# A change to a kernel

A Trainium2 kernel in raw Bass. Each change is traced through the code before it is run; then its result is given, and at the end why.

## The inputs

From the reference program:

~~~python
kernel_name = 'mk_adaln_d1_jaxref_r4_5ee368'
~~~

The reference program's inputs, by name, type and shape:

~~~text
L0_attn_x: float32 [4, 512, 512]
L0_attn_wq: float32 [512, 3072]
L0_attn_wkv_a: float32 [512, 192]
L0_attn_wkv_b: float32 [128, 4096]
L0_attn_wo: float32 [2048, 512]
L0_ffn_wa: float32 [512, 16]
L0_ffn_rg: float32 [16, 512, 256]
L0_ffn_rgb: float32 [16, 256]
L0_ffn_rw1: float32 [16, 512, 256]
L0_ffn_rb1: float32 [16, 256]
L0_ffn_rw2: float32 [16, 256, 512]
L0_ffn_rb2: float32 [16, 512]
L0_ffn_sg: float32 [2, 512, 256]
L0_ffn_sgb: float32 [2, 256]
L0_ffn_sw1: float32 [2, 512, 256]
L0_ffn_sb1: float32 [2, 256]
L0_ffn_sw2: float32 [2, 256, 512]
L0_ffn_sb2: float32 [2, 512]
L0_c: float32 [4, 512]
L0_wmod: float32 [512, 3072]
~~~

## The kernel

This version passes the check below. Parts that the changes do not touch are left out, as marked.

~~~python
from contextlib import ExitStack
import numpy as np
import concourse.bass as bass
from concourse import mybir
ALU = mybir.AluOpType
ACT = mybir.ActivationFunctionType
AX = mybir.AxisListType
F32 = mybir.dt.float32
F32R = mybir.dt.float32r
BF16 = mybir.dt.bfloat16
I32 = mybir.dt.int32
U32 = mybir.dt.uint32
B, S, D = 4, 512, 512
H, NOPE, ROPE, VD, LORA = 16, 128, 64, 128, 128
E, SH, F = 16, 2, 256
P = 128
DC = D // P
FC = F // P
TB = S // P
NT = B * TB
# ... lines 21 to 25 left out
TOP = 2
PB = P
NBLK = (B * S * TOP - E) // PB + E
NE = E + SH
VECS = 6
class Chain:
    def __init__(self, eng, sem, base=0):
        self.eng, self.sem, self.base, self.n = eng, sem, base, 0
    def after(self, ins):
        ins.then_inc(self.sem, 1)
        self.wait()
    def wait(self):
        self.n += 1
        self.eng.wait_ge(self.sem, self.base + self.n)
class Kernel:
# ... lines 41 to 45 left out
        self.mod_d = d("mod_d", [B, VECS * D], F32)
# ... lines 47 to 63 left out
    def ps(self, name, shape, dt, ctx):
        return ctx.enter_context(self.nc.psum_tensor(name, shape, dt))
    def sem(self, name):
        self.sems.append(self.nc.alloc_semaphore(name=name))
        return self.sems[-1]
# ... lines 69 to 73 left out
def split3(nc, out, pairs):
    last = None
    for n, (sh, sl, mh, ml) in enumerate(pairs):
        nc.tensor.matmul(out, sh, mh, start=n == 0, stop=False)
        nc.tensor.matmul(out, sh, ml, start=False, stop=False)
        last = nc.tensor.matmul(out, sl, mh, start=False, stop=n == len(pairs) - 1)
    return last
class Front:
# ... lines 82 to 93 left out
    def stats(self, nc, dve, b, x, seen):
        ch = Chain(dve, self.dch, b * (2 * TB))
# ... lines 96 to 99 left out
        dve.wait_ge(ch.sem, ch.base + ch.n)
        dve.sem_inc(self.step_v, 1)
# ... lines 102 to 104 left out
        dve.wait_ge(ch.sem, ch.base + ch.n)
# ... lines 106 to 114 left out
class Batch:
# ... lines 116 to 128 left out
        self.K = K
# ... lines 130 to 135 left out
    def raw(self, sp, b, e, q, shared):
# ... lines 137 to 141 left out
        for n, src in enumerate((ins["L0_ffn_" + g_][one, row, :], ins["L0_ffn_" + w_][one, row, :],
                                 ins["L0_ffn_" + d_][one, f_, o:o + D // 2])):
            sp.dma_start(self.rw[:, b, n * F:(n + 1) * F], src.rearrange("a p f -> (a p) f")).then_inc(self.raw_in[b], 16)
# ... lines 145 to 166 left out
def stage_front(K, N, X, A, W, modcol):
    nc = K.nc
    NQ = H * ROPE
    NC = LORA + ROPE
# ... lines 171 to 173 left out
    FEW = B - 1
# ... lines 175 to 180 left out
    with ExitStack() as ctx:
# ... lines 182 to 209 left out
        h_hi, h_full, h_lo = K.sem("p_h_hi"), K.sem("p_h_full"), K.sem("p_h_lo")
# ... lines 211 to 228 left out
        def sync(sp):
            def load_x(b):
                sp.dma_start(xs[b % 2][:, :, :], K.ins["L0_attn_x"][batch(b)].rearrange("(t p) n -> p t n", p=P)).then_inc(X.x_in[b % 2], 16)
# ... lines 232 to 249 left out
            def store_h(b):
                sp.wait_ge(h_hi, b * DC + DC)
                sp.wait_ge(h_lo, b * DC + DC)
# ... lines 253 to 266 left out
            def store_mod(v):
                sp.wait_ge(mod_ok, v - 1)
                sp.dma_start(K.mod_d[:, v * D:(v + 1) * D], W.mrow[:, v % 2]).then_inc(mod_out[v % 2], 16)
# ... lines 270 to 282 left out
            sp.dma_start(N.rows[:, :, :], K.ins["c_rope"].rearrange("a p n -> p a n")).then_inc(t_in, 16)
# ... lines 284 to 352 left out
        def scalar(act):
# ... lines 354 to 365 left out
            def take(h):
                act.wait_ge(tr, h + 1)
                nc.scalar.activation(W.wqT[:, :], pw, ACT.Copy).then_inc(ev, 1)
                nc.scalar.activation(W.kvT[:, :], pm[:, 0:KVD], ACT.Copy).then_inc(ev, 1)
# ... lines 370 to 389 left out
            for u in range(2):
                act.sem_inc(out_h[u], 16)
                act.sem_inc(out_q[u], 16)
            act.sem_inc(out_k, KST)
            act.sem_inc(out_c, 16)
# ... lines 395 to 398 left out
            for e in range(2):
                part = wcst[:, :, LORA + e:NC:2]
                for i in range(2):
                    o = P + (e * 2 + i) * HALF
                    nc.scalar.activation(wc[:, :, 0, o:o + HALF], part, ACT.Copy).then_inc(w_hi, 1)
# ... lines 404 to 439 left out
        def vector(dve):
# ... lines 441 to 448 left out
            def h_whole_low(b, c):
                v = b % 2
                dve.wait_ge(h_hi, b * DC + c + 1)
                nc.vector.tensor_scalar(hf[:, c % 2], px[:, c % 2], mc[:, v, 1, c:c + 1], mc[:, v, 0, c:c + 1],
                                        ALU.mult, ALU.add).then_inc(h_full, 1)
                dve.wait_ge(h_full, b * DC + c + 1)
                nc.vector.tensor_tensor(hT[v][:, c, 1], hf[:, c % 2], hT[v][:, c, 0].bitcast(F32), ALU.subtract).then_inc(h_lo, 1)
            def low(h):
# ... lines 457 to 461 left out
            def mod_row(v):
# ... lines 463 to 477 left out
                dve.sem_inc(mod_ok, 1)
# ... lines 479 to 481 left out
            def rope_key(b):
# ... lines 483 to 486 left out
                nc.vector.tensor_tensor(qc[0:ROPE, 1, 0], pc[ROPE:P, 1], tab[ROPE:P, 3], ALU.mult).then_inc(k_rd, 1)
# ... lines 488 to 496 left out
            def rotate(b, g):
                dve.wait_ge(qp, b * NG + g + 1)
                dve.wait_ge(rot, b * NG + g + 1)
                src = pq[:, g % 2 if b == FEW else 0]
# ... lines 501 to 503 left out
            dve.sem_inc(q_rd, 2)
            for credit in (r_lo, k_rd, rot):
                dve.sem_inc(credit, 1)
            dve.wait_ge(silu, 1)
            nc.vector.tensor_tensor(csg, csg, cs, ALU.mult).then_inc(silu, 1)
# ... lines 509 to 516 left out
            for e in range(2):
                part = wcst[:, :, LORA + e:NC:2]
# ... lines 519 to 563 left out
        def tensor(pe):
# ... lines 565 to 636 left out
            for b in range(FEW):
                pe.wait_ge(h_lo, b * DC + DC)
# ... lines 639 to 660 left out
            pe.wait_ge(h_lo, b * DC + DC)
# ... lines 662 to 672 left out
class SecondNorm:
    def __init__(self, K, ctx):
        self.K = K
# ... lines 676 to 680 left out
        self.rows = sb("n_rows", [P, 4, D], F32)
        self.b2 = sb("n_b2", [P, D], F32)
# ... lines 683 to 693 left out
    def prepare(self, pool):
        nc, ins = self.K.nc, self.K.ins["L0_ffn_sb2"]
        self.chain = Chain(pool, self.pch)
        nc.gpsimd.memset(self.acc[:, :, :], 0.0).then_inc(self.acc_used, 1)
        self.chain.after(nc.gpsimd.memset(self.half[:, :], -0.5))
        for e in range(SH):
            pool.dma_start(self.t[:, e], ins[e:e + 1, :].broadcast_to([P, D])).then_inc(self.loaded, 16)
        pool.wait_ge(self.loaded, 16 * SH)
        self.chain.after(nc.gpsimd.tensor_tensor(self.b2[:, :], self.t[:, 0], self.t[:, 1], ALU.add))
    def load(self, pool, b):
        K = self.K
        pool.dma_start(self.x[:, :, :], K.ins["L0_attn_x"][b].rearrange("(t p) n -> p t n", p=P)).then_inc(self.loaded, 16)
        pool.dma_start(self.rows[:, :, :].rearrange("p v n -> p (v n)"),
                       K.mod_d[b:b + 1, 2 * D:6 * D].broadcast_to([P, 4 * D])).then_inc(self.loaded, 16)
    def steps(self, pool, b):
        K, nc, tt = self.K, self.K.nc, self.K.nc.gpsimd.tensor_tensor
        ch = self.chain
        x, t, h = self.x, self.t, self.h
        def tiles(out, a, b_, op, sem):
            for i in range(TB):
                ins = tt(out[:, i:i + 1], a[:, i:i + 1], b_(i), op)
                if sem is ch.sem:
                    ins.then_inc(sem, 1)
                    ch.n += 1
            if sem is ch.sem:
                pool.wait_ge(ch.sem, ch.base + ch.n)
# ... lines 720 to 723 left out
        tiles(t, self.acc, row(0), ALU.mult, ch.sem)
# ... lines 725 to 728 left out
        for i in range(TB):
            nc.gpsimd.tensor_scalar(self.h[:, i], self.x[:, i], self.mv[:, i, 0:1], self.rs[:, i:i + 1],
                                    ALU.subtract, ALU.mult).then_inc(ch.sem, 1)
            ch.n += 1
        pool.wait_ge(ch.sem, ch.base + ch.n)
        tiles(h, h, row(2), ALU.mult, ch.sem)
        tiles(h, h, row(1), ALU.add, ch.sem)
        pool.dma_start(K.h2_d[b * S:(b + 1) * S].rearrange("(t p) n -> p t n", p=P), h[:, :, :]).then_inc(self.h2_out, 16)
        tiles(t, h, lambda i: self.b2[:, :].unsqueeze(1).broadcast_to([P, 1, D]), ALU.add, ch.sem)
        tiles(t, t, row(3), ALU.mult, ch.sem)
        tiles(x, x, tile_of(t), ALU.add, ch.sem)
    def last_share(self, dve, i):
        if i == 0:
            dve.wait_ge(self.loaded, 16 * SH + 32 * B)
        self.K.nc.vector.tensor_tensor(self.acc[:, i], self.acc[:, i], self.rows[:, 0], ALU.mult)
    def last_sums(self, dve, freed):
# ... lines 745 to 747 left out
        dve.sem_inc(freed, 1)
    def last_stats(self, i):
        self.K.nc.vector.bn_stats(self.st[:, i], self.x[:, i]).then_inc(self.dch, 1)
    def last_var(self, dve):
        dve.wait_ge(self.dch, 2 * TB)
        dve.sem_inc(self.step, 1)
# ... lines 754 to 760 left out
    def last_scaled(self, dve, h):
        dve.wait_ge(self.rstd_ok, 1)
        for i in range(TB):
            self.K.nc.vector.tensor_scalar(h[:, i], self.x[:, i], self.mv[:, i, 0:1], self.rs[:, i:i + 1],
                                           ALU.subtract, ALU.mult).then_inc(self.dch, 1)
    def last_modulated(self, dve, h, v, op, n, done=None):
        for i in range(TB):
            dve.wait_ge(self.dch, n * TB + i + 1)
            ins = self.K.nc.vector.tensor_tensor(h[:, i], h[:, i], self.rows[:, v], op).then_inc(self.dch, 1)
# ... lines 770 to 787 stand in the diff
        self.K.nc.vector.bn_stats(self.st[:, i], self.x[:, i]).then_inc(self.dch, 1)
    def stats(self, dve, n):
        nc = self.K.nc
        dve.wait_ge(self.dch, n * (2 * TB) + TB)
        dve.sem_inc(self.step, 1)
# ... lines 793 to 796 left out
def stage_attention(K, N, X, A, front, rotated, mask_z):
# ... lines 798 to 804 left out
    with ExitStack() as ctx:
# ... lines 806 to 881 left out
        with nc.Block() as block:
# ... lines 883 to 952 left out
            def _(pool):
# ... lines 954 to 972 left out
                pool.sem_inc(landed_h, 1)
                pool.wait_ge(b_in[1], 32)
                pool.sem_inc(landed, 1)
                for b in range(1, B):
# ... lines 977 to 983 left out
                    pool.sem_inc(landed_c, 1)
                    if b + 1 < B:
                        pool.wait_ge(h_in[(b + 1) % 2], 16 * (b // 2 + 1))
                        pool.sem_inc(landed_h, 1)
                        pool.wait_ge(b_in[(b + 1) % 2], 32 * (b // 2 + 1))
                        pool.sem_inc(landed, 1)
                    pool.wait_ge(ac, b * (PAIRS * TB) + TB)
                    pool.wait_ge(N.loaded, 16 * SH + 32 * b)
# ... lines 992 to 997 left out
                pool.wait_ge(N.loaded, 16 * SH + 32 * B)
            @block.scalar
            def _(act):
# ... lines 1001 to 1017 left out
                def p_high(g):
                    for k, (src, dst, _) in enumerate(groups):
                        act.wait_ge(pt, g * 3 + k + 1)
                        nc.scalar.activation(pT[:, 0, dst], src, ACT.Copy).then_inc(p_hi, 1)
# ... lines 1022 to 1044 left out
                for b in range(2):
                    act.sem_inc(ws_out[b], 32)
# ... lines 1047 to 1051 left out
            def _(dve):
                dve.sem_inc(p_lo, 1)
                front_vector(dve)
                for landed_ in (landed_h, landed, landed_c):
                    dve.sem_inc(landed_, 1)
                dve.sem_inc(o_lo, 1)
                dve.sem_inc(ac, TB)
                dve.wait_ge(mask_z, 2)
                def softmax(g, between):
                    for i in range(TB):
                        dve.wait_ge(sc, g * 4 + max(i + 1, 2))
                        dve.sem_inc(step_d, 1)
# ... lines 1064 to 1070 left out
                def q_low(g):
                    dve.wait_ge(q_hi, g + 1)
                    nc.vector.scalar_tensor_tensor(out=qT[:, 1], in0=psX[:, :], scalar=SCALE, in1=qT[:, 0].bitcast(F32),
                                                   op0=ALU.mult, op1=ALU.subtract).then_inc(q_lo, 1)
# ... lines 1075 to 1077 left out
                def p_low(g):
                    for k, (src, dst, _) in enumerate(groups):
                        dve.wait_ge(p_hi, g * 3 + k + 1)
                        nc.vector.tensor_tensor(pT[:, 1, dst], src, pT[:, 0, dst].bitcast(F32), ALU.subtract).then_inc(p_lo, 1)
# ... lines 1082 to 1084 left out
                def add_out(n, t, src=psZ[:, :]):
# ... lines 1086 to 1089 left out
                    nc.vector.tensor_tensor(acc[:, t], src, acc[:, t], ALU.add).then_inc(ac, 1)
# ... lines 1091 to 1121 left out
            def _(pe):
# ... lines 1123 to 1189 left out
                pe.sem_inc(ot, 1)
# ... lines 1191 to 1196 left out
def stage_ffn(K, N, w1):
    nc = K.nc
    NU = SH * FC
    LAST = B - 1
    RS = 3
    XS = 4
    NA = 8
    NG = 8
    NS = E + E * E + NBLK + P
    NK = NBLK + 1
    JL = NBLK // XS
    with ExitStack() as ctx:
        sb = lambda n, s, d, c=ctx: K.sb(n, s, d, c)
        w2 = sb("s_w2", [P, SH, FC, 2, D], F32R)
# ... lines 1211 to 1213 left out
        yT = ring2[:, 1:RS].rearrange("p r f s n -> p (r f) s n")
# ... lines 1215 to 1217 left out
        gbr = sb("s_gb", [P, D], F32)
# ... lines 1219 to 1222 left out
            hx = sb("s_hx", [P, 2, TB, D], F32, own)
# ... lines 1224 to 1243 left out
        nb, first, base = sb("s_nb", [P, E], F32), sb("s_first", [P, E], F32), sb("s_base", [P, E], F32)
        bef = sb("s_bef", [P, 2, NBLK], F32)
        bt = N.acc
        h3 = N.h
# ... lines 1248 to 1253 left out
        tt = free[:, 5 * NT * E:5 * NT * E + E * E].rearrange("p (e f) -> p e f", f=E)
# ... lines 1255 to 1258 left out
        rk, low, high = (by_tile(flat_of(n)) for n in range(3))
        rki = by_tile(flat_of(3)).bitcast(I32)
        own = flat_of(4)
        ids = flat_of(5)[:, 0:NT]
        hots = free[:, NT * E:3 * NT * E].rearrange("p (n e) -> p n e", e=E)
        prod = free[:, 3 * NT * E:5 * NT * E].rearrange("p (n e) -> p n e", e=E)
        spots = hx[:, :, :, :].rearrange("p s t n -> p (s t n)").bitcast(F32R).rearrange("p (m n) -> p m n", n=P)
        takes = ring2[:, 0].rearrange("p f s n -> p (f s n)")[:, 0:TOP * NT * NK].rearrange("p (m n) -> p m n", n=NK)
# ... lines 1267 to 1270 left out
        before = small[:, E:E + E * E].rearrange("p (e f) -> p e f", f=E)
        blk, blk1 = (small[:, E + E * E:E + E * E + n] for n in (NBLK, NK))
        line = small[:, NS - P:NS]
        gb4 = N.h
# ... lines 1275 to 1278 left out
        early, end_ = slice(0, LAST * TB), slice(LAST * TB, NT)
        pg = K.ps("s_pg", [P, 2, 2, S], F32, ctx)
        po = K.ps("s_po", [P, 2, D], F32, ctx)
        px = K.ps("s_px", [P, S], F32, ctx)
        pl = K.ps("s_pl", [P, S], F32, ctx)
        pr, pn = pl[:, NT * E:2 * NT * E], pl[:, 0:E]
        py = pl[:, 0:FC * PB]
        pgf = pg[:, :, :, :].rearrange("p a b n -> p (a b) n")
        final = {LAST: [po[:, 0], po[:, 1], px[:, :], pl[:, :]], 2: [pg[:, 0, 0], pg[:, 0, 1], pg[:, 1, 0], pg[:, 1, 1]]}
        sem = lambda n: K.sem("s_" + n)
        many = lambda n, c: [K.sem(f"s_{n}{i}") for i in range(c)]
        hx_in, sw1_in, sw2_in, wa_in = many("hx_in", 2), [K.shared_in, sem("sw1_in1")], many("sw2_in", SH), sem("wa_in")
        gb_in, bt_in, bt_out, c_in, br_in = sem("gb_in"), sem("bt_in"), sem("bt_out"), sem("c_in"), sem("br_in")
        h3_ok, acc_free, base3 = sem("h3_ok"), sem("acc_free"), sem("base3")
        bias_t, bias_ok, wa_hi, wa_ok = sem("bias_t"), sem("bias_ok"), sem("wa_hi"), sem("wa_ok")
        x_t, h_hi, h_lo = sem("x_t"), sem("h_hi"), sem("h_lo")
        lg, lt_ok, lg_t, wa_zero = sem("lg"), sem("lt_ok"), sem("lg_t"), sem("wa_zero")
        gate, up, ge, y_ok, y_hi, y_lo = sem("gate"), sem("up"), sem("ge"), sem("y_ok"), sem("y_hi"), sem("y_lo")
# ... lines 1297 to 1303 stand in the diff
        bs_zero, bs_hi, bs_ok, oh_ok = sem("bs_zero"), sem("bs_hi"), sem("bs_ok"), sem("oh_ok")
        fo, eg, em, et, e_hi, e_lo = sem("fo"), sem("eg"), sem("em"), sem("et"), sem("e_hi"), sem("e_lo")
        step_e, step_p = sem("step_e"), sem("step_p")
        oo, yo_ok, y_out = sem("oo"), sem("yo_ok"), many("y_out", 2)
        r_in, s_in, g4_in = many("r_in", NT), {0: sem("s_in0"), 2: sem("s_in2")}, sem("g4_in")
# ... lines 1309 to 1312 left out
        spot = lambda c, b: po[:, 1] if b in (1, 2) and c % 2 else (px[:, :] if b else pgf[:, c])
        def blocks(eng, step):
            for u in range(XS):
                step(0, u)
            with eng.Fori(1, JL - 1) as j:
                for u in range(XS):
                    step(j, u)
            for j in (JL - 1, JL):
                for u in range(XS):
                    if j * XS + u < NBLK:
                        step(j, u)
        def left(j, u, n):
# ... lines 1325 to 1331 stand in the diff
                def rows(b, s):
                    sp.dma_start(hx[:, s], K.h2_d[b * S:(b + 1) * S].rearrange("(t p) n -> p t n", p=P)).then_inc(hx_in[s], 16)
                def weights(dst1, dst2, e, s1, s2):
                    if dst1 is not None:
                        sp.dma_start(dst1.rearrange("p c s n -> p (c s n)").bitcast(F32),
                                     K.w1s_d[e].rearrange("p c s n -> p (c s n)")).then_inc(s1, 16)
                    if dst2 is not None:
# ... lines 1339 to 1342 left out
                def gbs(b):
                    sp.dma_start(gbr[:, :], K.mod_d[b:b + 1, 5 * D:6 * D].broadcast_to([P, D])).then_inc(gb_in, 16)
# ... lines 1345 to 1349 left out
                sp.dma_start(bst[0:SH], K.ins["L0_ffn_sgb"]).then_inc(wa_in, 16)
                sp.dma_start(bst[SH:2 * SH], K.ins["L0_ffn_sb1"]).then_inc(wa_in, 16)
                rows(2, 0)
                weights(w1[:, 1], None, E + 1, sw1_in[1], None)
                sp.dma_start(small, K.ins["c_small"].broadcast_to([P, NS])).then_inc(c_in, 16)
# ... lines 1355 to 1361 left out
                sp.wait_ge(h_lo, LAST * DC)
# ... lines 1363 to 1365 left out
                sp.dma_start(K.h2_d[LAST * S:B * S].rearrange("(t p) n -> p t n", p=P), h3[:, :, :]).then_inc(h3_out, 16)
# ... lines 1367 to 1370 left out
                sp.wait_ge(up, NU)
# ... lines 1372 to 1378 left out
                sp.wait_ge(up, 2 * NU)
                weights(ring1[:, 1], None, 1, pre1_in[1], None)
                sp.wait_ge(taken, 1)
                weights(None, ring2[:, 0], 0, None, pre2_in[0])
                sp.wait_ge(pre1_in[0], 16)
                sp.sem_inc(landed1, 1)
                sp.wait_ge(pre2_in[0], 16)
                sp.sem_inc(landed2, 1)
                sp.wait_ge(sh_o, 2 * TB)
                for e in (1, 2):
                    weights(None, ring2[:, e], e, None, pre2_in[e])
                for e in (1, 2):
                    sp.wait_ge(pre1_in[e], 16)
# ... lines 1392 to 1400 stand in the diff
                    sp.sem_inc(step_p, 1)
                    sp.dma_start(ring1[:, s].rearrange("p c s n -> p (c s n)").bitcast(F32),
                                 K.w1s_d[bass.ds(e, 1)].rearrange("a p c s n -> (a p) (c s n)")).then_inc(rw1_in[s], 16)
                    sp.dma_start(ring2[:, s].rearrange("p f s n -> p (f s n)").bitcast(F32),
                                 K.w2s_d[bass.ds(e, 1)].rearrange("a p f s n -> (a p) (f s n)")).then_inc(rw2_in[s], 16)
                    sp.wait_ge(rw1_in[s], i * 16)
                    sp.sem_inc(landed1, 1)
                    sp.wait_ge(rw2_in[s], i * 16)
                    sp.sem_inc(landed2, 1)
                with sp.Fori(1, E // RS) as i:
                    for s in range(RS):
# ... lines 1412 to 1417 stand in the diff
                             K.h2T_d.rearrange("p c s n -> p (c s n)")).then_inc(late_in, 16)
                sp.wait_ge(tr, NBLK)
                sp.dma_start(total[0][:, :, :], K.sum_d[0].rearrange("t p n -> p t n")).then_inc(s_in[0], 16)
# ... lines 1421 to 1427 left out
                for i in range(NA):
                    sp.wait_ge(o_out[i], 16 * (NT // NA))
            @block.gpsimd
            def _(pool):
                N.chain = Chain(pool, N.pch)
                nc.gpsimd.memset(ones[:, :], 1.0).then_inc(zero, 1)
                N.last_rstd(pool)
                def spots_of(b):
                    for k in range(TOP):
                        for n in range(b * TB, b * TB + TB):
                            m = nc.gpsimd.tensor_scalar(spots[:, k * NT + n], line, low[:, k, n:n + 1], ids[:, n:n + 1],
                                                        ALU.is_equal, ALU.mult)
                    m.then_inc(spots_ok, 1)
                pool.wait_ge(rk_ok, 1)
# ... lines 1442 to 1449 stand in the diff
                                            ).then_inc(x_in[k % XS], 16)
                def store(k):
                    pool.wait_ge(yo_ok, k + 1)
                    pool.dma_start(K.y_d[k * PB:(k + 1) * PB, :], yo[:, k % 2]).then_inc(y_out[k % 2], 16)
                pool.wait_ge(token_ok, 1)
                pool.wait_ge(tab_ok, 1)
# ... lines 1456 to 1465 stand in the diff
                        load_x(k + XS)
                    if k:
                        store(k - 1)
# ... lines 1469 to 1471 left out
                for i, t in enumerate(turns):
# ... lines 1473 to 1476 left out
                    for k in range(TOP):
# ... lines 1478 to 1481 left out
            def _(act):
# ... lines 1483 to 1485 left out
                def logits(b):
                    act.wait_ge(lg, b + 1)
                    src = px if b == LAST else po[:, 0]
                    nc.scalar.activation(lt[:, :], src[0:2 * E, :], ACT.Copy).then_inc(lt_ok, 1)
                def gelu(b, m):
                    n = place_of[b] * NU + m
                    act.wait_ge(gate, n + 1)
                    if m >= 2 or place_of[b] == B - 1:
                        act.wait_ge(y_lo, n - 1)
                    elif b:
                        act.wait_ge(base_ok, place_of[b] * TB - 1 + m)
                    nc.scalar.activation(ys[:, m % 2], pg[:, m % 2, 0], ACT.Gelu, bias=bT[:, m % FC, m // FC:m // FC + 1]).then_inc(ge, 1)
                def y_high(b, m):
                    act.wait_ge(y_ok, place_of[b] * NU + m + 1)
                    nc.scalar.activation(yT[:, m, 0], ys[:, m % 2], ACT.Copy).then_inc(y_hi, 1)
                def affinity(g, part):
                    act.wait_ge(lg_t, (LAST, B)[g])
# ... lines 1503 to 1534 left out
                def one_hot(k, u):
                    nc.scalar.activation(oh[:, u], sel[:, bass.ds(k, 1)].broadcast_to([P, P]), ACT.Copy).then_inc(oh_ok, 1)
# ... lines 1537 to 1544 left out
                act.wait_ge(tab_ok, 1)
# ... lines 1546 to 1548 left out
                def step(j, u):
# ... lines 1550 to 1559 left out
                    nc.scalar.activation(y2[:, u % 2], pg[:, u % 2, 0, 0:F], ACT.Gelu).then_inc(eg, 1)
# ... lines 1561 to 1563 left out
                    nc.scalar.activation(eT[:, u % 2, 0], py.rearrange("p (f n) -> p f n", f=FC), ACT.Copy).then_inc(e_hi, 1)
                blocks(act, step)
                def scaled(i):
                    t = turns[i]
                    act.wait_ge(r_in[t], 32)
                    if i >= NA:
                        act.wait_ge(o_out[i % NA], 16)
                    nc.scalar.activation(at[:, i % NA], got[i % NG][:, i % (NG // 2) * TOP], ACT.Copy, scale=wt[:, 0, t:t + 1]).then_inc(a_ok, 1)
                act.wait_ge(oo, NBLK)
                for m in range(NU):
                    gelu(LAST, m)
# ... lines 1575 to 1589 stand in the diff
                over = lambda a, part: a[:, part].unsqueeze(2).broadcast_to([P, wide_of(part), E])
                under = lambda a, part: a.unsqueeze(1).broadcast_to([P, wide_of(part), E])
                tt_, v = nc.vector.tensor_tensor, nc.vector
                ch = Chain(dve, dch)
                def h_low(b, c):
                    dve.wait_ge(h_hi, turn(c, b) + 1)
                    tt_(hT[:, b, c, 1], spot(c, b), hT[:, b, c, 0].bitcast(F32), ALU.subtract).then_inc(h_lo, 1)
                def times(b, m):
                    n = place_of[b] * NU + m
                    dve.wait_ge(up, n + 1)
                    dve.wait_ge(ge, n + 1)
                    v.scalar_tensor_tensor(out=ys[:, m % 2], in0=pg[:, m % 2, 1], scalar=bT[:, m % FC, SH + m // FC:SH + m // FC + 1],
                                           in1=ys[:, m % 2], op0=ALU.add, op1=ALU.mult).then_inc(y_ok, 1)
                def y_low(b, m):
                    dve.wait_ge(y_hi, place_of[b] * NU + m + 1)
                    tt_(yT[:, m, 1], ys[:, m % 2], yT[:, m, 0].bitcast(F32), ALU.subtract).then_inc(y_lo, 1)
                def update(b, t):
                    n = b * TB + t
                    if t == 0:
                        dve.wait_ge(bt_in, 16 * b + 16)
                        dve.wait_ge(gb_in, 16 * b + 16)
                    dve.wait_ge(sh_o, n + 1)
                    tt_(ys[:, t % 2], po[:, t % 2], gbr[:, :], ALU.mult).then_inc(so_ok, 1)
                    dve.wait_ge(so_ok, n + 1)
# ... lines 1614 to 1618 left out
                def best(m, hot, g, part):
# ... lines 1620 to 1630 left out
                    else:
                        tt_(mb[:, part], oh1[:, part], oh2[:, part], ALU.add).then_inc(mb_ok, 1)
                def ranked(g, part):
                    dve.wait_ge(ranks, 2 * g + 1)
                    for k, hot in enumerate((oh1, oh2)):
                        ch.after(tt_(t1[:, part], pr[:, part.start * E:part.stop * E].rearrange("p (t e) -> p t e", e=E),
                                     hot[:, part], ALU.mult))
                        ch.after(v.tensor_reduce(rk[:, k, part], t1[:, part], AX.X, ALU.add))
                    ch.after(v.tensor_copy(rki[:, :, part], rk[:, :, part]))
                    ch.after(v.tensor_scalar(rki[:, :, part], rki[:, :, part], PB.bit_length() - 1, None, ALU.logical_shift_right))
                    ch.after(v.tensor_copy(high[:, :, part], rki[:, :, part]))
                    ch.after(v.scalar_tensor_tensor(out=low[:, :, part], in0=high[:, :, part], scalar=-float(PB),
                                                    in1=rk[:, :, part], op0=ALU.mult, op1=ALU.add))
                    dve.sem_inc(rk_ok, 1)
                def counts():
# ... lines 1646 to 1648 left out
                    ch.after(tt_(tt, before, nb[:, :].unsqueeze(1).broadcast_to([P, E, E]), ALU.mult))
                    ch.after(v.tensor_reduce(first[:, :], tt, AX.X, ALU.add))
                def blocks_of():
                    ch.after(tt_(prod, hots, first[:, :].unsqueeze(1).broadcast_to([P, TOP * NT, E]), ALU.mult))
                    ch.after(v.tensor_reduce(own, prod, AX.X, ALU.add))
                    ch.after(tt_(own, own, flat_of(2), ALU.add))
                    for k in range(TOP):
# ... lines 1656 to 1661 stand in the diff
                def shares():
                    ch.after(v.scalar_tensor_tensor(out=pos[:, :, :], in0=by_tile(own), scalar=float(PB), in1=low,
                                                    op0=ALU.mult, op1=ALU.add))
                    ch.after(tt_(mt[:, :], m1[:, :], m2[:, :], ALU.add))
                    ch.after(v.reciprocal(mt[:, :], mt[:, :]))
                    ch.after(tt_(wt[:, 0], m1[:, :], mt[:, :], ALU.mult))
                    ch.after(tt_(wt[:, 1], m2[:, :], mt[:, :], ALU.mult))
                    ch.after(v.tensor_copy(lead[:, :], first[:, :]))
                    ch.after(tt_(first[:, :], first[:, :], nb[:, :], ALU.add))
                    ch.after(tt_(cmp, first[:, :].unsqueeze(1).broadcast_to([P, NBLK, E]),
                                 blk.unsqueeze(2).broadcast_to([P, NBLK, E]), ALU.is_le))
                def tables():
# ... lines 1674 to 1683 left out
                    dve.sem_inc(tab_ok, 1)
# ... lines 1685 to 1694 left out
                v.tensor_copy(bT[:, :, :], po[:, 0, 0:FC * 2 * SH].rearrange("p (f a) -> p f a", f=FC)).then_inc(bias_ok, 1)
# ... lines 1696 to 1708 left out
                h_low(2, 1)
                times(0, 1)
                y_low(0, 1)
                h_low(2, 2)
                h_low(2, 3)
                N.last_modulated(dve, h3, 2, ALU.mult, 3)
                times(0, 2)
                y_low(0, 2)
                N.last_modulated(dve, h3, 1, ALU.add, 4, h3_ok)
                constants_()
                times(0, 3)
# ... lines 1720 to 1734 stand in the diff
                best(m2, oh2, 1, end_)
                times(1, 1)
                y_low(1, 1)
# ... lines 1738 to 1743 stand in the diff
                tables()
                times(1, 3)
                y_low(1, 3)
                tokens()
# ... lines 1748 to 1752 left out
                def rows(k, j, u):
# ... lines 1754 to 1756 left out
                    v.tensor_copy(yo[:, u % 2], po[:, u % 2]).then_inc(yo_ok, 1)
# ... lines 1758 to 1765 left out
                def step(j, u):
                    k = j * XS + u
                    if left(j, u, 1):
                        x_low(k + 1, u + 1)
                    dve.wait_ge(eg, k + 1)
                    tt_(y2[:, u % 2], pg[:, u % 2, 0, F:2 * F], y2[:, u % 2], ALU.mult).then_inc(em, 1)
                    if past(j, u, 1):
                        rows(k - 1, (j * 2 + (u - 1) // 2) * 16, u + 1)
# ... lines 1774 to 1779 stand in the diff
                def combine(its, shared=False):
                    n = done[0]
                    for i in its:
                        t = turns[i]
                        dve.wait_ge(a_ok, i + 1)
                        v.scalar_tensor_tensor(out=at[:, i % NA], in0=got[i % NG][:, i % (NG // 2) * TOP + 1], scalar=wt[:, 1, t:t + 1],
                                               in1=at[:, i % NA], op0=ALU.mult, op1=ALU.add).then_inc(cch, 1)
                    for k, i in enumerate(its):
                        dve.wait_ge(cch, n + k + 1)
                        tt_(at[:, i % NA], at[:, i % NA], gb4[:, turns[i] // TB], ALU.mult).then_inc(cch, 1)
                    for k, i in enumerate(its):
                        b, t = turns[i] // TB, turns[i] % TB
                        dve.wait_ge(cch, n + len(its) + k + 1)
                        if b in s_in:
                            dve.wait_ge(s_in[b], 16)
                        tt_(at[:, i % NA], at[:, i % NA], total[b][:, t], ALU.add).then_inc(cch if shared else o_ok, 1)
                    done[0] = n + (3 if shared else 2) * len(its)
                def finish(its):
                    n = done[0]
                    for i in its:
                        b, t = turns[i] // TB, turns[i] % TB
                        dve.wait_ge(sh_o, place_of[b] * TB + t + 1)
                        dve.wait_ge(cch, n)
                        tt_(total[b][:, t], final[b][t], gb4[:, b], ALU.mult).then_inc(cch, 1)
                    for k, i in enumerate(its):
                        b, t = turns[i] // TB, turns[i] % TB
                        dve.wait_ge(cch, n + k + 1)
                        tt_(at[:, i % NA], at[:, i % NA], total[b][:, t], ALU.add).then_inc(o_ok, 1)
                    done[0] = n + len(its)
                dve.wait_ge(g4_in, 16 * B)
                dve.wait_ge(base3, 1)
                for m in range(NU):
# ... lines 1812 to 1828 stand in the diff
            def _(pe):
                def x_trans(b, c):
                    n = turn(c, b)
                    if n >= 6:
                        pe.wait_ge(h_lo, n if b == LAST and c else n - 1)
                    src = N.h if b in (0, LAST) else hx[:, b % 2]
                    for t in range(TB):
                        m = nc.tensor.transpose(spot(c, b)[:, t * P:(t + 1) * P], src[:, t, c * P:(c + 1) * P], K.ident[:, :])
                    m.then_inc(x_t, 1)
                def router(b):
                    pe.wait_ge(h_lo, turn(DC - 1, b) + 1)
                    if b:
                        pe.wait_ge(lt_ok, b)
# ... lines 1842 to 1846 left out
                def by_token(b):
                    pe.wait_ge(lt_ok, b + 1)
                    for t in range(TB):
                        o = (b * TB + t) * E
                        m = nc.tensor.matmul(pl[:, o:o + E], lt[:, t * P:(t + 1) * P], two[:, :], start=True, stop=True)
                    m.then_inc(lg_t, 1)
                def first_(b, m, a, done):
                    n = place_of[b] * NU + m
                    e, f = m // FC, m % FC
                    h = late if b == 2 else hT[:, b]
                    if a == 0 and n >= 2:
# ... lines 1858 to 1876 stand in the diff
                def part(b, t, ms, dst=None):
                    for m in ms:
                        q = slice(t * P, (t + 1) * P)
                        o, y, w = po[:, t % 2] if dst is None else dst, yT[:, m, :, q], w2[:, m // FC, m % FC]
                        nc.tensor.matmul(o, y[:, 0], w[:, 0], start=m == 0, stop=False)
# ... lines 1882 to 1893 stand in the diff
                def closing(b):
                    n = place_of[b] * NU
                    if b == LAST:
                        pe.wait_ge(yo_ok, NBLK)
                        pe.wait_ge(e_lo, NBLK)
                    for t in range(2):
                        if b == 2:
                            pe.wait_ge(y_ok, n + 3)
                        if t == 0:
                            pe.wait_ge(y_lo, n + NU - 1)
                        part(b, t, range(NU - 1), final[b][t])
                    pe.wait_ge(y_lo, n + NU)
                    for t in range(2):
                        part(b, t, [NU - 1], final[b][t]).then_inc(sh_o, 1)
                    if b == 2:
                        pe.wait_ge(y_ok, n + NU)
                    for t in range(2, TB):
                        part(b, t, range(NU), final[b][t]).then_inc(sh_o, 1)
# ... lines 1912 to 1930 left out
                for m in range(2):
# ... lines 1932 to 1941 left out
                    first_(0, m, 1, up)
# ... lines 1943 to 1946 left out
                first_(0, 2, 0, gate)
                router(0)
                first_(0, 2, 1, up)
                by_token(0)
                router(1)
                first_(0, 3, 0, gate)
# ... lines 1953 to 1989 stand in the diff
                        pe.wait_ge(x_lo, k)
                    for c in range(DC):
                        m = nc.tensor.transpose(px[:, c * P:(c + 1) * P], xg[:, u % XS, c * P:(c + 1) * P], K.ident[:, :])
# ... lines 1993 to 1997 left out
                def gated(k, u, e, s):
# ... lines 1999 to 2011 left out
                    nc.tensor.matmul(pg[:, u % 2, 0], oh[:, u], bs[:, 0], start=False, stop=True).then_inc(fo, 1)
                    return ahead
                def out(k, u, e, s):
# ... lines 2015 to 2021 left out
                    nc.tensor.matmul(po[:, u % 2], oh[:, u], bs[:, 1], start=False, stop=True).then_inc(oo, 1)
                def step(k, e, s, old):
                    j, u = k // XS, k % XS
                    if k + 1 < NBLK:
                        trans(k + 1, (k + 1) // XS, (k + 1) % XS)
# ... lines 2027 to 2029 left out
                    if k == 1:
                        pe.wait_ge(so_ok, 2 * TB)
                    if k:
                        out(k - 1, (k - 1) % XS, *old)
                    pe.wait_ge(em, k + 1)
                    for f in range(FC):
# ... lines 2036 to 2042 stand in the diff
                        now, old = (expert(0), place(0)), None
                    second(1, t)
                    if t == 2:
                        pe.wait_ge(tab_ok, 1)
                        trans(0, 0, 0)
                pe.wait_ge(bs_ok, 1)
                pe.wait_ge(y_ok, 2 * NU)
# ... lines 2050 to 2063 left out
def program(nc, ins, out):
    with ExitStack() as ctx:
        K = Kernel(nc, ctx, ins, out)
        K_N = ExitStack()
        with K_N:
            N = SecondNorm(K, K_N)
# ... lines 2070 to 2072 left out
            K.rows_in, K.shared_in = nc.alloc_semaphore(name="x_rows_in"), nc.alloc_semaphore(name="x_shared_in")
# ... lines 2074 to 2109 left out
~~~

## The check

Each version is built for the chip and then run in the instruction-level simulator with its race detector on. The run must end, and the outputs must be finite and agree with the reference within bounds. A version can fail by a data race, a semaphore race, a deadlock, NaN or inf, wrong values, a read of memory that it has not written, or a refusal by the build. The simulator fills memory that was never written with NaN and refuses most reads of bytes that still belong to an earlier tile.

## Change 1, to the kernel above

~~~diff
--- before.py
+++ after.py
@@ -770,18 +770,11 @@
         if done is not None:
             dve.wait_ge(self.dch, (n + 2) * TB)
             dve.sem_inc(done, 1)
-    def last_base(self, pool, h, done):
-        tt, ch = self.K.nc.gpsimd.tensor_tensor, self.chain
-        for src, op in ((self.b2, ALU.add), (self.rows[:, 3], ALU.mult)):
-            for i in range(TB):
-                tt(h[:, i], h[:, i], src[:, :], op).then_inc(ch.sem, 1)
-                ch.n += 1
-            pool.wait_ge(ch.sem, ch.base + ch.n)
-        for i in range(TB):
-            tt(self.x[:, i], self.x[:, i], h[:, i], ALU.add).then_inc(ch.sem, 1)
-            ch.n += 1
-        pool.wait_ge(ch.sem, ch.base + ch.n)
-        pool.sem_inc(done, 1)
+    def last_base(self, ch, h, gate, i):
+        tt = self.K.nc.vector.tensor_tensor
+        ch.after(tt(h[:, i], h[:, i], self.b2[:, :], ALU.add))
+        ch.after(tt(h[:, i], h[:, i], gate[:, :], ALU.mult))
+        ch.after(tt(self.x[:, i], self.x[:, i], h[:, i], ALU.add))
     def stats_of(self, dve, n, i):
         if i == 0:
             dve.wait_ge(self.x1_ok, n + 1)
@@ -1297,7 +1290,7 @@
         sh_o, so_ok, base_ok = sem("sh_o"), sem("so_ok"), sem("base_ok")
         dch, sig, mb_ok, ranks, zero = sem("dch"), sem("sig"), sem("mb_ok"), sem("ranks"), sem("zero")
         rk_ok, spots_ok, takes_ok, taken, token_ok = sem("rk_ok"), sem("spots_ok"), sem("takes_ok"), sem("taken"), sem("token_ok")
-        tab_ok, h3_out = sem("tab_ok"), sem("h3_out")
+        tab_ok, h3_out, last_ok = sem("tab_ok"), sem("h3_out"), sem("last_ok")
         pre1_in, pre2_in, rw1_in, rw2_in = many("pre1_in", RS), many("pre2_in", RS), many("rw1_in", RS), many("rw2_in", RS)
         landed1, landed2 = sem("landed1"), sem("landed2")
         x_in, tr, x_hi, x_lo = many("x_in", XS), sem("tr"), sem("x_hi"), sem("x_lo")
@@ -1325,7 +1318,7 @@
             return not isinstance(j, int) or j * XS + u + n < NBLK
         def past(j, u, n):
             return not isinstance(j, int) or j * XS + u >= n
-        tiles_m = {LAST: [[], [], [0], [1, 2]], 2: [[8], [9], [10], [11, 12]]}
+        tiles_m = {LAST: [[], [0], [1, 2], [3, 4]], 2: [[14], [15], [], []]}
         with nc.Block() as block:
             @block.sync
             def _(sp):
@@ -1392,9 +1385,8 @@
                     sp.sem_inc(landed1, 1)
                     sp.wait_ge(pre2_in[e], 16)
                     sp.sem_inc(landed2, 1)
-                sp.wait_ge(base3, 1)
-                for b in range(B):
-                    sp.dma_start(gb4[:, b], K.mod_d[b:b + 1, 5 * D:6 * D].broadcast_to([P, D])).then_inc(g4_in, 16)
+                sp.wait_ge(so_ok, 2 * TB)
+                gbs(LAST)
                 sp.wait_ge(tab_ok, 1)
                 def expert(e, i, s):
                     sp.wait_ge(oo, sp.value_load(lead[0:1, bass.ds(e - 2, 1)], min_val=1, max_val=NBLK))
@@ -1412,6 +1404,9 @@
                         expert(i * RS + s, i, s)
                 for e in range(E // RS * RS, E):
                     expert(e, e // RS, e % RS)
+                sp.wait_ge(base3, 1)
+                for b in range(B):
+                    sp.dma_start(gb4[:, b], K.mod_d[b:b + 1, 5 * D:6 * D].broadcast_to([P, D])).then_inc(g4_in, 16)
                 sp.wait_ge(oo, sp.value_load(lead[0:1, E - 2:E - 1], min_val=1, max_val=NBLK))
                 sp.sem_inc(step_p, 1)
                 sp.dma_start(late.rearrange("p c s n -> p (c s n)").bitcast(F32),
@@ -1442,8 +1437,6 @@
                 pool.wait_ge(x_t, LAST * DC)
                 for b in range(LAST):
                     spots_of(b)
-                pool.wait_ge(rk_ok, 2)
-                spots_of(LAST)
                 def load_x(k):
                     pool.indirect_dma_start(out=xg[:, k % XS], out_offset=None, in_=K.h2_d,
                                             in_offset=bass.IndirectOffsetOnAxis(ap=token[:, k:k + 1], axis=0)
@@ -1456,10 +1449,8 @@
                 pool.wait_ge(h3_out, 16)
                 load_x(0)
                 pool.wait_ge(bs_ok, 1)
-                load_x(1)
-                load_x(2)
-                N.last_base(pool, h3, base3)
-                load_x(XS - 1)
+                for k in range(1, XS):
+                    load_x(k)
                 for k in range(NBLK):
                     if k + XS < NBLK:
                         pool.wait_ge(tr, k + 1)
@@ -1575,15 +1566,13 @@
                     y_high(LAST, m)
                     for i in tiles_m[LAST][m]:
                         scaled(i)
-                for i in range(3, 8):
+                for i in range(5, 14):
                     scaled(i)
                 for m in range(NU):
                     gelu(2, m)
                     y_high(2, m)
                     for i in tiles_m[2][m]:
                         scaled(i)
-                for i in range(13, 16):
-                    scaled(i)
             @block.vector
             def _(dve):
                 wide_of = lambda part: part.stop - part.start
@@ -1656,6 +1645,12 @@
                         half = slice(k * NT, (k + 1) * NT)
                         tt_(takes[:, half], own[:, half].unsqueeze(2).broadcast_to([P, NT, NK]),
                             blk1.unsqueeze(1).broadcast_to([P, NT, NK]), ALU.is_equal).then_inc(takes_ok, 1)
+                def last_spots():
+                    for k in range(TOP):
+                        for n in range(LAST * TB, NT):
+                            m = v.tensor_scalar(spots[:, k * NT + n], line, low[:, k, n:n + 1], ids[:, n:n + 1],
+                                                ALU.is_equal, ALU.mult)
+                    m.then_inc(last_ok, 1)
                 def tokens():
                     dve.wait_ge(taken, 1)
                     v.tensor_copy(token[:, :], pl[:, 0:NK]).then_inc(token_ok, 1)
@@ -1720,15 +1715,15 @@
                 y_low(0, 3)
                 best(m1, oh1, 0, early)
                 best(m2, oh2, 0, early)
+                h_low(LAST, 0)
                 update(0, 0)
-                h_low(LAST, 0)
-                ranked(0, early)
                 update(0, 1)
                 h_low(LAST, 1)
                 update(0, 2)
                 h_low(LAST, 2)
                 update(0, 3)
                 h_low(LAST, 3)
+                ranked(0, early)
                 times(1, 0)
                 y_low(1, 0)
                 best(m1, oh1, 1, end_)
@@ -1738,6 +1733,7 @@
                 ranked(1, end_)
                 counts()
                 blocks_of()
+                last_spots()
                 times(1, 2)
                 y_low(1, 2)
                 shares()
@@ -1774,6 +1770,13 @@
                     dve.wait_ge(e_hi, k + 1)
                     tt_(eT[:, u % 2, 1], py.rearrange("p (f n) -> p f n", f=FC), eT[:, u % 2, 0].bitcast(F32),
                         ALU.subtract).then_inc(e_lo, 1)
+                    if not past(j, u, XS):
+                        if u == 0:
+                            dve.wait_ge(gb_in, 16 * 3)
+                            dve.wait_ge(h3_out, 16)
+                        N.last_base(ch, h3, gbr, u)
+                        if u == TB - 1:
+                            dve.sem_inc(base3, 1)
                 blocks(dve, step)
                 rows(NBLK - 1, (NBLK - 1) // 2 * 16, NBLK - 1)
                 done = [0]
@@ -1812,17 +1815,20 @@
                     times(LAST, m)
                     y_low(LAST, m)
                     combine(tiles_m[LAST][m])
-                for its in ([3], [4, 5], [6, 7]):
-                    combine(its)
+                for i in (5, 6, 7):
+                    combine([i])
+                combine([8], True)
+                combine([9], True)
+                finish([8, 9])
+                combine([10], True)
+                finish([10])
+                combine([11], True)
+                finish([11])
+                combine([12, 13], True)
                 for m in range(NU):
                     times(2, m)
                     y_low(2, m)
                     combine(tiles_m[2][m], True)
-                    if m:
-                        finish([7 + m])
-                finish([11])
-                combine([13], True)
-                combine([14, 15], True)
                 for i in range(12, 16):
                     finish([i])
             @block.tensor
@@ -1858,19 +1864,16 @@
                         pe.wait_ge(y_ok, n - 1)
                     if b == 0:
                         pe.wait_ge(sw1_in[e], 16)
-                        if m == 0:
-                            pe.wait_ge(h_lo, DC)
                     o = slice(a * F + f * P, a * F + (f + 1) * P)
-                    split3(nc, pg[:, m % 2, a], [(w1[:, e, c, 0, o], w1[:, e, c, 1, o], h[:, c, 0], h[:, c, 1])
-                                                 for c in range(DC)]).then_inc(done, 1)
+                    for c in range(DC):
+                        if b == 0 and m == 0 and a == 0:
+                            pe.wait_ge(h_lo, c + 1)
+                        nc.tensor.matmul(pg[:, m % 2, a], w1[:, e, c, 0, o], h[:, c, 0], start=c == 0, stop=False)
+                        nc.tensor.matmul(pg[:, m % 2, a], w1[:, e, c, 0, o], h[:, c, 1], start=False, stop=False)
+                        r = nc.tensor.matmul(pg[:, m % 2, a], w1[:, e, c, 1, o], h[:, c, 0], start=False, stop=c == DC - 1)
+                    r.then_inc(done, 1)
                 def second(b, t):
-                    i = b * TB + t
-                    if i >= 2:
-                        pe.wait_ge(so_ok, i - 1)
-                    if i == 0:
-                        pe.wait_ge(y_lo, NU)
-                        for e in range(SH):
-                            pe.wait_ge(sw2_in[e], 16)
+                    pe.wait_ge(so_ok, b * TB + t - 1)
                     q = slice(t * P, (t + 1) * P)
                     split3(nc, po[:, t % 2], [(yT[:, m, 0, q], yT[:, m, 1, q], w2[:, m // FC, m % FC, 0], w2[:, m // FC, m % FC, 1])
                                               for m in range(NU)]).then_inc(sh_o, 1)
@@ -1882,12 +1885,16 @@
                         nc.tensor.matmul(o, y[:, 0], w[:, 1], start=False, stop=False)
                         last = nc.tensor.matmul(o, y[:, 1], w[:, 0], start=False, stop=m == NU - 1)
                     return last
-                def first_two(b):
+                def first_two(b, between=None):
                     for t in range(2):
-                        pe.wait_ge(so_ok, b * TB + t - 1)
                         if t == 0:
+                            pe.wait_ge(lt_ok, LAST)
                             pe.wait_ge(y_lo, b * NU + NU - 1)
+                            for e in range(SH):
+                                pe.wait_ge(sw2_in[e], 16)
                         part(b, t, range(NU - 1))
+                        if t == 0 and between is not None:
+                            between()
                     pe.wait_ge(y_lo, b * NU + NU)
                     for t in range(2):
                         part(b, t, [NU - 1]).then_inc(sh_o, 1)
@@ -1953,37 +1960,38 @@
                 by_token(1)
                 router(2)
                 first_(0, 3, 1, up)
-                by_token(2)
-                second(0, 0)
+                first_two(0, lambda: by_token(2))
                 pe.wait_ge(h3_ok, 1)
                 x_trans(LAST, 0)
-                second(0, 1)
                 order(0, early)
+                second(0, 2)
                 x_trans(LAST, 1)
-                second(0, 2)
+                second(0, 3)
                 x_trans(LAST, 2)
-                second(0, 3)
+                first_(1, 0, 0, gate)
                 x_trans(LAST, 3)
-                first_(1, 0, 0, gate)
+                first_(1, 0, 1, up)
                 router(LAST)
-                first_(1, 0, 1, up)
                 pe.wait_ge(rk_ok, 1)
+                first_(1, 1, 0, gate)
                 by_token(LAST)
-                first_(1, 1, 0, gate)
                 first_(1, 1, 1, up)
                 order(1, end_)
                 tally()
                 for m in range(2, NU):
                     first_(1, m, 0, gate)
                     first_(1, m, 1, up)
-                def take():
-                    pe.wait_ge(spots_ok, B)
-                    for k in range(TOP):
+                def take(o):
+                    k = o // NT
+                    if o % NT == 0:
                         pe.wait_ge(takes_ok, k + 1)
-                        for n in range(k * NT, (k + 1) * NT):
-                            r = nc.tensor.matmul(pl[:, 0:NK], spots[:, n], takes[:, n], start=n == 0, stop=n == TOP * NT - 1)
-                    r.then_inc(taken, 1)
-                take()
+                    if o == 0:
+                        pe.wait_ge(spots_ok, LAST)
+                    if o == LAST * TB:
+                        pe.wait_ge(last_ok, 1)
+                    for n in (o, o + 1):
+                        m = nc.tensor.matmul(pl[:, 0:NK], spots[:, n], takes[:, n], start=n == 0, stop=n == TOP * NT - 1)
+                    return m
                 def trans(k, j, u):
                     pe.wait_ge(x_in[u % XS], j * 16 + 16)
                     if past(j, u % XS, 1):
@@ -2036,7 +2044,21 @@
                         m = nc.tensor.transpose(py[:, f * PB:(f + 1) * PB], y2[:, u % 2, f * P:(f + 1) * P], K.ident[:, :])
                     m.then_inc(et, 1)
                     return ahead
-                first_two(1)
+                pe.wait_ge(so_ok, TB)
+                pe.wait_ge(y_lo, NU + NU - 1)
+                o = 0
+                for t in range(2):
+                    for m in range(NU - 1):
+                        q, y, w = slice(t * P, (t + 1) * P), yT[:, m], w2[:, m // FC, m % FC]
+                        for a, i in ((0, 0), (0, 1), (1, 0)):
+                            nc.tensor.matmul(po[:, t], y[:, a, q], w[:, i], start=m + a + i == 0, stop=False)
+                            if o < TOP * NT:
+                                taking = take(o)
+                                o += 2
+                taking.then_inc(taken, 1)
+                pe.wait_ge(y_lo, 2 * NU)
+                for t in range(2):
+                    part(1, t, [NU - 1]).then_inc(sh_o, 1)
                 for t in (2, 3):
                     if t == 3:
                         pe.sem_inc(step_e, 1)
~~~

### Trace

1. Hunks in order.
   - `last_base` moves from Pool to DVE, per tile, with a `gate` operand.
   - New semaphore `last_ok`; `tiles_m` is redistributed.
   - SP: `gbs(LAST)` now follows `so_ok >= 8`; the `gb4` loads move behind the expert loops.
   - Pool: `spots_of(LAST)` and `last_base` go, and `load_x(1..3)` become consecutive.
   - ACT: `scaled` order. DVE: `last_spots` on `spots`/hx, `h_low`/`ranked` order, base work in steps 0..3, `combine`/`finish` order.
   - PE: per-c `h_lo` waits, `first_two(0)` on po, new x_trans/second order, `take` spread through the batch-1 products in bank pl.

2. `last_base` trips. `if not past(j, u, XS)` with int j=0 gives k=0..3, so true four times. Inside Fori j is not an int, so `past` is true and nothing is emitted; the tail j is far above 0. TB = XS = 4, so `u == TB - 1` fires once and base3 = 1. Each operation goes through `ch.after`, 12 in all, so each read follows its write. A register loop never repeats those absolute waits.

3. Operands: does DVE see `b2`, `x`, `h` and `gbr` written?
   - `b2` is a Pool write in `prepare`, waited by Pool's own chain. DVE later waits `rstd_ok`, which the earlier DVE use of the same statistics needs.
   - `gbr`: update uses batches 0 and 1 (`gb_in` 16, 32), and `gbs(LAST)` brings 48 = `16 * 3`. SP issues it after `so_ok >= 8`, that is after all eight reads `tt_(ys..., po..., gbr)`. Its source columns 5D:6D equal `rows[:, 3]` of the load 2D:6D.
   - `h` is still read by the store to h2_d; `dve.wait_ge(h3_out, 16)` closes that. PE's transposes of `N.h` precede `h_low(LAST, 3)` on DVE.

4. Does `gb4 = N.h` get overwritten early? SP waits `base3` before the four loads, and DVE waits `g4_in, 16 * B` after blocks. SP now sits in expert loops first; they wait on `oo`, which needs DVE steps, which need `gb_in` 48 and `h3_out`. Both DMAs are issued on SP before `tab_ok`. No cycle.

5. Pool: `load_x(3)` used to follow `last_base`. If xg shares bytes with `rows` (the declaration is left out), the new gate no longer reads `rows[:, 3]`. The reads of rows in `last_share` and `last_modulated` lie before `tab_ok` on DVE. The removed `rk_ok, 2` wait is implied by `token_ok` and `tab_ok`.

6. `last_spots`: n = 12..15 and 28..31 of 32 blocks of 128 floats in hx, disjoint from Pool's.
   - Are hx's rows finished with? PE's transposes for batches 1 and 2 precede the LAST ones, whose `h_hi` DVE has waited for.
   - `low` was written through `ch.after` in `ranked(1, end_)`. `line` and `ids` were read by Pool with only `last_rstd`'s wait, `rk_ok` and `x_t` before, so their writers are ordered through DVE or ahead of it.
   - Two pointer scalars of the same fp32 dtype satisfy the Trainium skill's VectorE rule on scalar operands. The increment sits on the eighth instruction; the same skill describes the VectorE queue as strict FIFO with a drain between operations.

7. `take`: 2 x 3 x 3 = 18 slots, o = 0,2,..,30 uses 16, and TOP*NT = 32.
   - o=0 waits `takes_ok` 1 and `spots_ok` 3 (Pool makes three). o=12 waits `last_ok`; o=16 waits `takes_ok` 2; o=28 and 30 come later.
   - `taking` is the o=30 matmul, with n=31 and stop.
   - pl and po are separate banks, so the `first_mm` rule of the Trainium skill's PSUM page (one bank per zero region) keeps the open po groups intact.
   - DVE's reads of `pn` and `pr` precede `takes_ok`. `tokens` waits `taken`; SP replaces ring2[:, 0] only after `taken`.
   - DVE finishes `last_spots` before `times(1, 2)`, whose `y_low` gives the `y_lo >= 7` that PE awaits, so no cycle.

8. `first_(0,0,0)` waits `h_lo` 1..4. It writes pgf[:,0], which is also spot(0,0). That bank's ACT and DVE reads are both done at `h_lo` 1, while `h_low(0,1..3)` still read banks 1..3. Writes to pgf[:,1] come in a=1, after `h_lo` 4. The old `h_lo, DC` wait for batch 0 fits turn(c,0)=c. The three products keep split3's order.

9. `first_two(0)`: po[:,0] was the logits' bank, closed by `lt_ok, LAST` = 3. po[:,1] was spot for batch 2, closed by router(2)'s `h_lo` wait. Waits for `sw2_in` and `y_lo` 3, 4 are kept. second(0,2) waits `so_ok` 1, second(0,3) 2; batch 1 waits 4 inline, then 5 and 6, each the previous reader of that po bank.

10. PE against DVE for batch LAST.
    - x_trans(0); order (needs best); second(0,2) needs update(0,0), after h_low(LAST,0).
    - x_trans(1) needs `h_lo` 13; second(0,3) needs update(0,1), before h_low(LAST,1).
    - x_trans(2) needs 14. update(0,2) needs `sh_o` 3, already issued. first_(1,0,0) needs `y_ok` 3.
    - x_trans(3) needs 15; update(0,3) needs `sh_o` 4. PE then waits `rk_ok` 1, which DVE reaches after h_low(LAST,3).
    - by_token(LAST) still follows that wait, so pl is not written while `ranked` reads `pr`. y_high(1,0) follows times(1,0), after update(0,3), hence after every read of yT for batch 0. No cycle; ACT's middle order is left out.

11. Tail. DVE combines 0; 1,2; 3,4; 5; 6; 7; 8; 9; finishes 8,9; 10; 11; combines 12,13; then 14 and 15 inside batch 2. ACT scales 0; 1,2; 3,4; 5..13; 14; 15: all 16 in the same order. `o_ok` still rises in order of i. scaled(13) needs o_out[5], from combine([5]).

12. Can finish([11]) before times(2,0) block? It needs all LAST `sh_o`. y_high(2,0) overwrites yT with no wait but `y_ok`, through `up` of batch 2. The passing order therefore needs closing(LAST) ahead of first_(2,0,1) on PE, and PE does not need times(2,0) for it. combine([12,13]) now wants `s_in[2]` earlier; its SP issue is left out.

13. Weighing: no printed line leaves an access unordered or a count short. The riskiest new access is DVE's overwrite of `N.h`, closed by `dve.wait_ge(h3_out, 16)` and, against gb4, by `sp.wait_ge(base3, 1)`. The residual doubt is a hang from the unseen issue point of `s_in[2]` or from ACT's unseen order. The forecast is that the version passes.

Verdict before the run: it passes the check (chance of passing: 77 in 100).

### Result

The version passed the check. It also gave the right result on a Trainium2 chip.

## Why change 1 passed

A near version failed with a data race:

~~~text
RaceCondition: Single-core race (core 0)
READ(s_hx) without proper synchronization with prior op WRITE(s_hx) which is Pool instruction #213, but this READ is only synchronized with Pool instructions through #212.
Prior Instruction I-9401 :  PL TensorScalarPtr out=[dt.float32r@s_hx_set+1024:[[4096, 128], [1, 128]]] in=[dt.float32@n_rows_set+319:[[2048, 128], [1, 128]], dt.float32@n_t_set+1704:[[2048, 128], [1, 1]], dt.float32@n_t_set+1832:[[2048, 128], [1, 1]]] op0=AluOpType.is_equal reverse0=False op1=AluOpType.mult reverse1=False apply_transpose=False is_tensor_scalar_addr=False is_scalar_tensor_tensor=False is_tensor_tensor_scan=False negate_second_output=False 
[cut]
~~~

From that version to this one:

~~~diff
--- before.py
+++ after.py
@@ -1291,5 +1291,5 @@
         dch, sig, mb_ok, ranks, zero = sem("dch"), sem("sig"), sem("mb_ok"), sem("ranks"), sem("zero")
         rk_ok, spots_ok, takes_ok, taken, token_ok = sem("rk_ok"), sem("spots_ok"), sem("takes_ok"), sem("taken"), sem("token_ok")
-        tab_ok, h3_out = sem("tab_ok"), sem("h3_out")
+        tab_ok, h3_out, last_ok = sem("tab_ok"), sem("h3_out"), sem("last_ok")
         pre1_in, pre2_in, rw1_in, rw2_in = many("pre1_in", RS), many("pre2_in", RS), many("rw1_in", RS), many("rw2_in", RS)
         landed1, landed2 = sem("landed1"), sem("landed2")
@@ -1651,5 +1651,5 @@
                             m = v.tensor_scalar(spots[:, k * NT + n], line, low[:, k, n:n + 1], ids[:, n:n + 1],
                                                 ALU.is_equal, ALU.mult)
-                    m.then_inc(spots_ok, 1)
+                    m.then_inc(last_ok, 1)
                 def tokens():
                     dve.wait_ge(taken, 1)
@@ -1989,5 +1989,5 @@
                         pe.wait_ge(spots_ok, LAST)
                     if o == LAST * TB:
-                        pe.wait_ge(spots_ok, B)
+                        pe.wait_ge(last_ok, 1)
                     for n in (o, o + 1):
                         m = nc.tensor.matmul(pl[:, 0:NK], spots[:, n], takes[:, n], start=n == 0, stop=n == TOP * NT - 1)
~~~

The easiest place to break was PE's new `take`. It reads `spots` blocks that two engines now write. Pool's `spots_of` covers batches 0 to 2, with three increments of `spots_ok`. DVE's `last_spots` covers n = 12 to 15 and 28 to 31.

Here the counts are separate. `pe.wait_ge(spots_ok, LAST)` can reach 3 only through all three Pool calls, and `pe.wait_ge(last_ok, 1)`, taken at o = 12, only through DVE.

In the near version DVE ended with `m.then_inc(spots_ok, 1)`. Two Pool calls plus DVE could then meet `spots_ok >= 3` while Pool was still writing batch 2. The message fits: the write is at `s_hx_set+1024`, and 1024 / 128 = 8, which is block n = 8, the first block of Pool's third call. It is Pool #213, and the read is covered only through #212. The message does not print the reading instruction; it is likely a `take` matmul.

The deciding rule comes from the code and the message: a count vouches for a given producer only if no other producer's increment can stand in for it. The three differing lines remove exactly that substitution.

The new version also passed on a chip. The near version on a chip is not run.

The trace in hindsight. Step 7 decided it: "`spots_ok` 3 (Pool makes three)" and "o=12 waits `last_ok`" are the two separate counts on which `take` waits for `spots`. It did not ask what a shared count would allow, and step 13 named the overwrite of `N.h` as the riskiest access instead; that overwrite is also sound, through `h3_out` and `base3`.

Recounted and right: 18 slots with 16 used, `y_lo` 7, `so_ok` waits 1, 2, 4, 5, 6, and `gb_in` 48.

Left-out lines or inference carried part of step 3 (`rstd_ok` ordering `b2`), step 6 (the writers of `line` and `ids`), step 10 (ACT's middle order) and step 12 (PE's closing order and the issue of `s_in[2]`). The pass settles the two hang doubts for this version.

To carry over. When part of a buffer's writes moves to another engine, check each reader's wait count: if both engines increment one semaphore, list the mixes that reach the count and see whether one leaves a needed write unfinished.
